# A change to a kernel

A Trainium2 kernel in raw Bass. Each change is traced through the code before it is run; then its result is given, and at the end why.

## The inputs

From the reference program:

~~~python
kernel_name = 'mk_cond_seq_d1_seqx_r2_4bd396'
~~~

The reference program's inputs, by name, type and shape:

~~~text
x: float32 [8, 1024, 512]
cond_1024: float32 [8, 512]
L0_cond_Wqkv: float32 [512, 1536]
L0_cond_Wproj: float32 [512, 512]
L0_cond_bproj: float32 [512]
L0_cond_W1: float32 [512, 2048]
L0_cond_b1: float32 [2048]
L0_cond_W2: float32 [2048, 512]
L0_cond_b2: float32 [512]
L0_cond_g1: float32 [512]
L0_cond_be1: float32 [512]
L0_cond_g2: float32 [512]
L0_cond_be2: float32 [512]
L0_cond_Wada: float32 [512, 3072]
L0_cond_bada: float32 [3072]
~~~

## The kernel

This version passes the check below. Parts that the changes do not touch are left out, as marked.

~~~python
from contextlib import ExitStack
import concourse.bass as bass
from concourse import mybir
ALU = mybir.AluOpType
ACT = mybir.ActivationFunctionType
AX_X = mybir.AxisListType.X
F32 = mybir.dt.float32
F32R = mybir.dt.float32r
P = 128
EPS = 1e-5
MASKED = -1e30
LOWEST = -3e38
GH = 4
HALF = 512
QUART = 256
NCH = 20
SLOTS = NCH // 2
BODY_STEPS = 2 * NCH
BODY_SLOTS = 2 * SLOTS
ERING = 8
SRING = 2
XB = 512
NXR = XB // P
AHEAD = 3
A_TURNS = 4
A_NV, A_NQK = 4, 8
# ... lines 27 to 31 left out
HIGH = (1, 0)
LOW = (0, 1)
QK_RING = 4
V_RING = 4
# ... lines 36 to 49 left out
RA = 256
OUT_LAG = 3
ATT_AT, ATT_SPLIT_AT, BASE_AT = 0, 1, 4
INVERT_AT = {5: 0, 9: 1, 14: 2, 15: 3}
PROJECT_AT = (5, 6)
RESIDUAL_AT = (6, 7)
# ... lines 56 to 64 stand in the diff
        for kt in range(2 * quarter + 2):
            q0 = max(QUART * quarter, P * kt)
            out.append((quarter, kt, q0, QUART * (quarter + 1) - q0))
    return out
MAXES = (
# ... lines 70 to 79 left out
NMX = len(MAXES)
# ... lines 81 to 83 left out
CHUNKS = score_chunks()
DIAG = [c for c, (_, kt, q0, _) in enumerate(CHUNKS) if q0 == P * kt]
DIAG_SLOTS = [i for i in range(SLOTS) if 2 * i in DIAG]
OTHER_SLOTS = [i for i in range(SLOTS) if i not in DIAG_SLOTS]
LAST_SLOT = {CHUNKS[2 * i][0]: i for i in DIAG_SLOTS}
# ... lines 89 to 104 left out
def wait(eng, sem, value):
    if isinstance(value, int) and value <= 0:
        return
    eng.wait_ge(sem, value)
def build(nc, x, cond, Wqkv, Wproj, bproj, W1, b1, W2, b2, g1, be1, g2, be2, Wada, bada, out):
    B, T, D = x.shape
    H, HD = 16, 32
    F = W1.shape[1]
    KT = D // P
    FT = F // P
    ROWS = B * T
    QK3 = 3 * D
    SCALE = float(HD) ** -0.5
    IPB = H // GH
    NIT = B * IPB
    NU = NIT // 2
    NXB = ROWS // XB
    NA = ROWS // RA
    NR = RA // P
    KTN = T // P
    assert NIT == NA == 32 and NXB == NU == 16 and KT == 4 and NR == 2 and T == 1024 and IPB == 4
    x_rows = x.rearrange("b t d -> (b t) d")
    out_rows = out.rearrange("b t d -> (b t) d")
    qk_dram = nc.dram_tensor("qk_split", (2, IPB, P, 2, ROWS), F32, kind="Internal").ap()
    v_dram = nc.dram_tensor("values", (ROWS, D), F32, kind="Internal").ap()
    o_dram = nc.dram_tensor("attended", (D, ROWS), F32, kind="Internal").ap()
    s_dram = nc.dram_tensor("sums", (H, ROWS), F32, kind="Internal").ap()
    mod_dram = nc.dram_tensor("modulation", (6, B, D), F32, kind="Internal").ap()
    with ExitStack() as keep:
        sems = {}
        def sem(name):
            if name not in sems:
                sems[name] = keep.enter_context(nc.semaphore(name))
            return sems[name]
        def sb(stack, name, shape, dt=F32):
            return stack.enter_context(nc.sbuf_tensor(name, shape, dt))
        def sb_full_low(stack, name, shape):
            with nc.sbuf_tensor(name + "_full", shape, F32) as full:
                pass
            return full, sb(stack, name + "_l", shape, F32R)
        def psum(stack, name, shape):
            return stack.enter_context(nc.psum_tensor(name, shape, F32))
        ident = sb(keep, "ident", [P, P])
        coef = sb(keep, "coef", [P, 4, B, KT])
        b1c = sb(keep, "b1c", [P, FT])
        gb = sb(keep, "gb", [P, 4, KT])
        power = sb(keep, "power", [P, NXR])
        att = ExitStack()
        wqkv_h = sb(att, "wqkv_h", [P, KT, QK3], F32R)
        wqkv, wqkv_l = sb_full_low(att, "wqkv", [P, KT, QK3])
        xin = sb(att, "xin", [P, NXR, D])
# ... lines 156 to 167 stand in the diff
        e = sb(att, "e", [P, ERING, GH, QUART])
        qst = sb(att, "qst", [P, 2, GH, HALF], F32R)
        es = sb(att, "es", [P, SRING, GH, QUART])
        xn_first = es[:].rearrange("p s h q -> p (s h q)").rearrange("p (r d) -> p r d", r=NXR)
        with ExitStack() as setup:
# ... lines 173 to 184 stand in the diff
        psS = psum(att, "psS", [P, GH, HALF])
        psT = psum(att, "psT", [P, 2, HALF])
        psA = psum(att, "psA", [P, 2, HALF])
        psO = psA[:, 0, :]
        att.close()
        mlp = ExitStack()
        NP1 = (F + D) * KT // 1024
        wa_h = sb(mlp, "w1p_h", [P, NP1, 1024], F32R)
        wa, wa_l = sb_full_low(mlp, "w1p", [P, NP1, 1024])
        w1_h, w1_l = (t[:, 0:KT * F // 1024].rearrange("p a b -> p (a b)").rearrange("p (k f) -> p k f", k=KT)
# ... lines 195 to 221 stand in the diff
        m_loaded = [sem(f"m_loaded{s}") for s in range(2)]
        max_loaded = [sem(f"max_loaded{s}") for s in range(2)]
        v_loaded = [sem(f"v_loaded{s}") for s in range(2)]
        qk_stored = [sem(f"qk_stored{s}") for s in range(QK_RING)]
        v_stored = [sem(f"v_stored{s}") for s in range(V_RING)]
        o_stored = [sem(f"o_stored{s}") for s in range(2)]
        A_NLO = A_NQK
        w1_v = W1.rearrange("(k p) (h f) -> p k h f", p=P, h=2)
        w2_v = W2.rearrange("(k p) d -> p k d", p=P)
        wp_v = Wproj.rearrange("(k p) d -> p k d", p=P)
# ... lines 232 to 239 stand in the diff
            i = u * 2 + ahead
            return i // IPB, i % IPB
# ... lines 242 to 262 left out
        def _(sp):
# ... lines 264 to 267 left out
                sp.dma_start(gb[:, n], v).then_inc(sem("small_loaded"), 16)
            sp.dma_start(b1c[:], b1).then_inc(sem("small_loaded"), 16)
# ... lines 270 to 288 left out
                  .then_inc(sem("mod_stored"), 16)
# ... lines 290 to 298 left out
                sp.wait_ge(sem("o_copied"), i * 4 + n + 1)
# ... lines 300 to 314 left out
                wait(sp, sem("scores_ready"),
                     u * (2 * BODY_STEPS) + (ahead - 1) * (2 * NCH) + (4 * (LAST_SLOT[p] + 1) if p else 0))
# ... lines 317 to 320 left out
                wait(sp, sem("scores_ready"), u * (2 * BODY_STEPS) + (ahead - 1) * (2 * NCH) + 4 * (LAST_SLOT[p] + 1))
# ... lines 322 to 324 left out
            def load_max(u, ahead):
# ... lines 326 to 329 left out
                wait(sp, sem("max_formed"), u * (2 * NMX) + (ahead - 1) * NMX)
                past(sp, "sp")
                for tile, kind in ((kmx, K), (qmx, Q)):
                    src = qk_dram[kind, hg, :, HIGH[kind]] if isinstance(u, int) else \
# ... lines 334 to 336 left out
            def load_v(u, ahead):
# ... lines 338 to 343 left out
                src = v_dram[bass.ds(b * T, T)].rearrange("(k p) c -> p k c", p=P)
# ... lines 345 to 348 left out
            for ia in range(2):
                for n in range(A_NV, A_ITEMS):
# ... lines 351 to 354 left out
                    if ia == 1 and n == A_NV + IPB:
                        store_modulation(2, 6)
                        sp.wait_ge(sem("mod_stored"), 32)
# ... lines 358 to 364 left out
                load_q(0, 0, p)
            load_max(0, 1)
# ... lines 367 to 372 stand in the diff
                if isinstance(u, int) and u == NU - 1:
                    src = wp_v[:, 2 * q:2 * q + 2]
                    dst = wa[:, n].rearrange("p (k d) -> p k d", k=2)
                else:
                    src = w1_v[:, bass.ds((u - PIECE_BODY) * 2 + q // 2, 1), q % 2].rearrange("p k f -> p (k f)")
                    dst = wa[:, bass.ds(n, 1)].rearrange("p a f -> p (a f)")
                sp.dma_start(dst, src).then_inc(sem(f"w1p_loaded{q}"), 16)
            def body(u, with_a, with_ln, after_a, pieces):
                last = isinstance(u, int) and u == NU - 1
                for s in range(BODY_STEPS):
# ... lines 383 to 400 left out
                    if item and item[1] >= A_NV:
                        a_store(*item)
                    if with_ln and s in LOAD_X_AT:
# ... lines 404 to 409 stand in the diff
            body(NU - AHEAD - 1, True, False, True, 0)
            body(NU - AHEAD, False, False, True, 4)
            body(NU - 2, False, False, False, 4)
            body(NU - 1, False, False, False, 2)
            o_store(NU - 1, 1, 2)
# ... lines 415 to 461 stand in the diff
            with sp.Fori(1, NA // 2 - 1) as uu:
                for par in range(2):
                    during(uu * 2 + par, par, True, True)
# ... lines 465 to 467 left out
            for par in range(2):
                sp.wait_ge(sem(f"out_stored{par}"), 16 * (NA // 2))
        @block.tensor
        def _(pe):
            pe.wait_ge(sem("ident_ready"), 1)
            pe.wait_ge(sem("silu_ready"), 1)
            for k in range(KT):
                mm = pe.transpose(psA[:, 0, k * B:(k + 1) * B], csb[:, 3, k * P:(k + 1) * P], ident[0:B, 0:B])
            mm.then_inc(sem("cond_turned"), 1)
            pe.wait_ge(sem("cond_copied"), 1)
            def modulation(first, end):
                for n in range(first, end + 1):
                    if n < end:
                        pe.wait_ge(sem(f"wada_loaded{n}"), 16)
                        wait(pe, sem("mod_ready"), n - 1)
                        for k in range(KT):
                            mm = pe.matmul(psT[0:B, n % 2, :], sT[:, k, :], wada[:, n, k, :],
                                           start=(k == 0), stop=(k == KT - 1))
                        mm.then_inc(sem("mod_formed"), 1)
                    if n > first:
                        pe.wait_ge(sem("mod_ready"), n)
                        for k in range(KT):
                            c = ((n - 1) * KT + k) * B
                            mm = pe.transpose(psS[:, int(n > 2), c:c + B], mod[:, n - 1, k * P:(k + 1) * P], ident[0:B, 0:B])
# ... lines 492 to 543 left out
                    wait(pe, sem("m_turned"), i)
# ... lines 545 to 551 left out
                mm.then_inc(sem("max_formed"), 1)
# ... lines 553 to 566 left out
                wait(pe, sem("exp_done"), u * (2 * BODY_STEPS) + (first - 1 if with_a or first < 3 else first - 2))
# ... lines 568 to 572 left out
                mm.then_inc(sem("scores_ready"), 1)
            def added_sums(u, t):
                h, i = divmod(t, SLOTS)
                pe.wait_ge(sem("added"), (u * 2 + h) * SLOTS + i + 1)
                past(pe, "pe")
                for hd in range(GH):
                    mm = pe.matmul(psO[HD * hd:HD * (hd + 1), QUART:2 * QUART], ones[:],
# ... lines 580 to 582 left out
            def values(u, t):
# ... lines 584 to 589 left out
                if CHUNKS[2 * i][1] == 0:
                    wait(pe, sem("o_copied"), it * 4 + 3 - CHUNKS[2 * i][0])
                if i in DIAG_SLOTS:
                    pe.wait_ge(sem("masked"), it * len(DIAG) + 2 * DIAG_SLOTS.index(i) + 2)
                else:
                    pe.wait_ge(sem("exp_done"), (u * BODY_STEPS + 2 * t + 2) * 2)
                past(pe, "pe")
                for d in range(2):
                    quarter, kt, q0, w = CHUNKS[2 * i + d]
                    c = q0 - QUART * quarter
                    for hd in range(GH):
                        mm = pe.matmul(psO[HD * hd:HD * (hd + 1), c:c + w], vst[:, h, kt, HD * hd:HD * (hd + 1)],
                                       e[:, (2 * t + d) % ERING, hd, 0:w], start=(kt == 0), stop=True,
                                       skip_group_check=True)
                if i in DIAG_SLOTS:
                    for hd in range(GH):
                        mm = pe.matmul(psO[HD * hd:HD * (hd + 1), QUART:QUART + P], ones[:],
                                       e[:, 2 * t % ERING, hd, 0:P], start=False, stop=True, skip_group_check=True)
                    pe.wait_ge(sem("added"), it * SLOTS + i + 1)
                    past(pe, "pe")
                    for hd in range(GH):
# ... lines 611 to 616 stand in the diff
                    h, r = divmod(s, NCH)
                    ahead = u == 0 and s == 0
# ... lines 619 to 638 left out
                        values(u, t - 1)
                    if late:
# ... lines 641 to 646 stand in the diff
                if ia == 0:
                    pe.wait_ge(sem("wqkv_lo"), KT // 2)
# ... lines 649 to 664 left out
            for u in range(1, NU - AHEAD - 1):
                body(u, True, True)
            body(NU - AHEAD - 1, True, False)
# ... lines 668 to 699 stand in the diff
            def mlp_out(u, m):
                if isinstance(u, int) and u == 0 and m % 2 == 0:
                    pe.wait_ge(sem("w2_lo"), m // 2 + 1)
                pe.wait_ge(sem("h_lo"), u * FT + m + 1)
                for r in range(NR):
# ... lines 705 to 711 stand in the diff
            def rows(u, par, prepare):
                for m in range(FT):
                    hidden(u, par, m)
                    if prepare:
                        if m in PROJECT_AT:
                            project(u + 1, 1 - par, PROJECT_AT.index(m))
                        if m == TURN2_AT:
                            turn2(u + 1)
                    if m >= OUT_LAG:
# ... lines 721 to 730 stand in the diff
                for par in range(2):
                    rows(uu * 2 + par, par, True)
            rows(NA - 2, 0, True)
# ... lines 734 to 737 left out
        def _(act):
            act.wait_ge(sem("cond_loaded"), 16)
            act.activation(csb[:, 1], csb[:, 0], ACT.Exp, scale=-1.0).then_inc(sem("cond_exp"), 1)
# ... lines 741 to 743 left out
            def a_modulate(ia, k, alone):
                b = ia // 2
                act.wait_ge(sem("a_turned"), ia * A_TURNS + k + 1)
                ca, cb = (coef[:, w, b, k:k + 1] if isinstance(ia, int) else
# ... lines 748 to 750 left out
            def a_copy(ia, n, alone):
                if n < A_NV:
                    wait(act, v_stored[n % V_RING], (ia * (A_NV // V_RING) + n // V_RING) * 16)
                    dst, src = vout[:, n % V_RING], psA[:, item_bank(n, alone), :]
                else:
                    m = n - A_NV
                    wait(act, qk_stored[m % QK_RING], (ia * (A_NQK // QK_RING) + m // QK_RING) * 16)
                    dst, src = qk_hl[:, m % QK_RING, LOW[m // IPB]], psA[:, item_bank(n, alone), :]
                act.wait_ge(sem("a_formed"), ia * A_ITEMS + n + 1)
                act.activation(dst, src, ACT.Copy).then_inc(sem("a_copied"), 1)
            def exps(u, s, with_a):
# ... lines 762 to 765 left out
                for hp in range(2):
                    act.wait_ge(sem("scores_ready"), (u * BODY_STEPS + s) * 2 + hp + 1)
                    act.activation(e[:, s % ERING, 2 * hp:2 * hp + 2, 0:w], score_bank(s, hp, with_a)[:, :, 0:w],
                                   ACT.Exp, scale=SCALE).then_inc(sem("exp_done"), 1)
            def o_copy(u, it, n):
                i = u * 2 + it
                wait(act, o_stored[n % 2], i * 64 + n // 2 * 32)
                act.wait_ge(sem("pv_done"), i * SLOTS + LAST_SLOT[3 - n] + 1)
                act.activation(o_sb[:, n % 2, :], psO, ACT.Copy).then_inc(sem("o_copied"), 1)
# ... lines 775 to 779 left out
            def v_store(ia, n):
                act.wait_ge(sem("a_copied"), ia * A_ITEMS + n + 1)
                past(act, "act")
                act.dma_start(v_dram[bass.ds(ia * XB + n * P, P)], vout[:, n]).then_inc(v_stored[n], 16)
            def place_max(u, ahead, half):
                wait(act, sem("scores_ready"),
                     u * (2 * BODY_STEPS) + (ahead - 1) * (2 * NCH) + 4 * (LAST_SLOT[2 * half] + 1))
                act.wait_ge(sem("m_turned"), u * 2 + ahead + 1)
# ... lines 788 to 793 stand in the diff
                    h, r = divmod(s, NCH)
                    exps(u, s, with_a)
# ... lines 796 to 804 left out
                        a_copy(u + AHEAD, item_ended(s), False)
                    if with_ln and s in TURN_AT:
# ... lines 807 to 812 stand in the diff
            act.wait_ge(sem("coef_ready"), 1)
            for k in range(A_TURNS):
# ... lines 815 to 826 left out
            body(NU - AHEAD - 1, True, False, True, 0)
            body(NU - AHEAD, False, False, True, 4)
# ... lines 829 to 852 stand in the diff
                act.activation(h_full[:, m % 4, :], psH[:, m % 4, 0:RA], ACT.Gelu, bias=b1c[:, m:m + 1])\
# ... lines 854 to 864 stand in the diff
                for par in range(2):
                    rows(uu * 2 + par, par, True)
            rows(NA - 2, 0, True)
            rows(NA - 1, 1, False)
        @block.vector
        def _(dve):
            dve.memset(mx[:], LOWEST).then_inc(sem("mx_set"), 1)
            dve.memset(kst[96:97].bitcast(F32), -1.0).then_inc(sem("kst_set"), 1)
# ... lines 873 to 877 left out
            dve.tensor_tensor(csb[:, 3], csb[:, 0], csb[:, 2], ALU.mult).then_inc(sem("silu_ready"), 1)
            def wqkv_low(k):
                dve.wait_ge(sem("wqkv_hi"), k + 1)
                dve.tensor_tensor(wqkv_l[:, k, :], wqkv[:, k, :], wqkv_h[:, k, :].bitcast(F32),
                                  ALU.subtract).then_inc(sem("wqkv_lo"), 1)
# ... lines 883 to 947 left out
                dve.wait_ge(sem("max_formed"), i * NMX + n + 1)
# ... lines 949 to 966 left out
                dve.tensor_copy(m_row[:], psS[0:GH * KTN, 0, 0:P]).then_inc(sem("m_turned"), 1)
# ... lines 968 to 996 left out
            dve.wait_ge(sem("small_loaded"), 5 * 16)
# ... lines 998 to 1035 left out
            def invert(u, k):
                dve.wait_ge(sem("o_loaded"), 5 * 16 * (u + 1))
                dve.reciprocal(oin[:, 1, k], oin[:, 1, k]).then_inc(sem("sums_inverted"), 1)
# ... lines 1039 to 1051 stand in the diff
                dve.tensor_tensor(bias1[:, 0], bias1[:, 0], gate1[:], ALU.mult).then_inc(sem("bias1_ready"), 1)
                dve.wait_ge(sem("bias1_ready"), u + 1)
                dve.wait_ge(sem("xc_loaded"), 16 * (u + 1))
                dve.tensor_tensor(xc[:], xc[:], bias1[:].to_broadcast([P, NR, D]), ALU.add)\
                   .then_inc(sem("xc_based"), 1)
            def residual(u, par, r):
                dve.wait_ge(sem("projected"), u * NR + r + 1)
                wait(dve, sem("y_added"), 2 * (u - 1) + r - 1)
                dve.tensor_tensor(tmp[:, r], psP[:, r], gate1[:], ALU.mult).then_inc(sem("gated"), 1)
                dve.wait_ge(sem("gated"), u * NR + r + 1)
# ... lines 1062 to 1072 stand in the diff
                    past(dve, "dve")
                    dve.bn_aggr(aggr2[:, r], stats2[:, r]).then_inc(sem("ln2_aggr"), 1)
                dve.wait_ge(sem("ln2_aggr"), u * NR + NR)
                dve.tensor_scalar_add(veps2[:], aggr2[:, :, 1], EPS).then_inc(sem("ln2_veps"), 1)
# ... lines 1077 to 1098 stand in the diff
                dve.tensor_copy(h_h[:, m % 4, :], h_full[:, m % 4, :]).then_inc(sem("h_hi"), 1)
            def finish(u, par):
# ... lines 1101 to 1112 stand in the diff
                if m == ATT_SPLIT_AT:
                    attended_split(u, par)
                if m == BASE_AT:
# ... lines 1116 to 1130 left out
            def rows(u, par, prepare, inverts):
# ... lines 1132 to 1137 left out
                    if inverts and m in INVERT_AT:
                        invert(u + 2, INVERT_AT[m])
            for k in range(KT):
# ... lines 1141 to 1149 stand in the diff
                for par in range(2):
                    rows(uu * 2 + par, par, True, True)
            rows(NA - 2, 0, True, False)
# ... lines 1153 to 1155 left out
        def _(pool):
            pool.memset(ident[:], 0.0).then_inc(sem("pool_set"), 1)
            pool.memset(mask_q[:], 0.0).then_inc(sem("pool_set"), 1)
            pool.memset(power[:], -0.5).then_inc(sem("pool_set"), 1)
# ... lines 1160 to 1177 left out
            def mask(u, s):
                if s % NCH in DIAG:
                    pool.wait_ge(sem("exp_done"), (u * BODY_STEPS + s) * 2 + 2)
                    past(pool, "pool")
                    at = e[:, s % ERING, :, 0:P]
                    pool.affine_select(out=at, in_=at, compare_op=ALU.is_ge, fill=0.0, base=0,
                                       pattern=[[0, GH], [1, P]], channel_multiplier=-1).then_inc(sem("masked"), 1)
            def add(u, t):
                h, i = divmod(t, SLOTS)
                first, second, to = e[:, 2 * t % ERING], e[:, (2 * t + 1) % ERING], es[:, i % SRING]
                if i in DIAG_SLOTS:
                    pool.wait_ge(sem("masked"), (u * 2 + h) * len(DIAG) + 2 * DIAG_SLOTS.index(i) + 2)
                    first, second, to = first[:, :, P:QUART], second[:, :, 0:P], to[:, :, 0:P]
                else:
                    pool.wait_ge(sem("exp_done"), (u * BODY_STEPS + 2 * t + 2) * 2)
                last = (i - SRING) % SLOTS
                if last in DIAG_SLOTS:
                    wait(pool, sem("pv_done"), u * BODY_SLOTS + t - SRING + 1)
                else:
                    wait(pool, sem("summed"), (u * 2 + h) * len(OTHER_SLOTS) + OTHER_SLOTS.index(last) + 1)
                past(pool, "pool")
                pool.tensor_tensor(to, first, second, ALU.add).then_inc(sem("added"), 1)
            def piece_low(u, q, part):
                n = (u - PIECE_BODY) * 4 + q
                cols = slice(part * 512, (part + 1) * 512)
# ... lines 1203 to 1208 stand in the diff
                    if s % 2 == 1:
                        add(u, s // 2)
                    item = ended(u, s - 1, with_a, after_a)
                    if item:
# ... lines 1213 to 1218 stand in the diff
                            piece_low(u, q, part)
            a_rstd(0)
            for k in (1, 3):
# ... lines 1222 to 1232 left out
                body(u, True, True, True, 0)
            body(NU - AHEAD - 1, True, False, True, 0)
# ... lines 1235 to 1262 stand in the diff
            rows(NA - 1, False)
_INS = ['x', 'cond_1024', 'L0_cond_Wqkv', 'L0_cond_Wproj', 'L0_cond_bproj', 'L0_cond_W1', 'L0_cond_b1',
# ... lines 1265 to 1288 left out
~~~

## The check

Each version is built for the chip and then run in the instruction-level simulator with its race detector on. The run must end, and the outputs must be finite and agree with the reference within bounds. A version can fail by a data race, a semaphore race, a deadlock, NaN or inf, wrong values, a read of memory that it has not written, or a refusal by the build. The simulator fills memory that was never written with NaN and refuses most reads of bytes that still belong to an earlier tile.

## Change 1, to the kernel above

~~~diff
--- before.py
+++ after.py
@@ -56,9 +56,13 @@
 STATS_AT, RSTD_AT, NORM_AT, TURN2_AT, REST_AT = 8, 9, 10, 11, 11
 ROWS_HI_AT, ROWS_LO_AT = 12, 13
 FINISH_AT = OUT_LAG - 1
+FIRST_LOAD_AT, FIRST_RELOAD_AT = 14, 30
+FIRST_PROJECT_AT, FIRST_TURN2_AT, FIRST_RSTD_AT, FIRST_MODULATE_AT = (25, 26), 35, 33, 37
+W2_SHIFT, W2_EARLY, W2_EARLY_AT = 4, 2, 36
 PIECE_BODY = 13
 PIECE_AT = {7: 0, 15: 1, 23: 2, 31: 3}
 PIECE_LOW_LAG = 2
+SMALL = sum(-(-n // 8) * 8 for n in (128, 32, 24, 8, 4, 4, 32, 64, 32, 128))
 def score_chunks():
     out = []
     for quarter in reversed(range(4)):
@@ -156,12 +160,6 @@
         xm_h = sb(att, "xm_h", [P, KT, XB], F32R)
         xm_l = sb(att, "xm_l", [P, KT, XB], F32R)
         qk_hl = sb(att, "qk_hl", [P, QK_RING, 2, XB])
-        mask_q = sb(att, "mask_q", [P, 1, 1, P])
-        sT = sb(att, "sT", [P, KT, B])
-        stats = sb(att, "stats", [P, NXR, 6])
-        aggr = sb(att, "aggr", [P, NXR, 2])
-        rstd = sb(att, "rstd", [P, NXR])
-        veps = sb(att, "veps", [P, NXR])
         vout = sb(att, "vout", [P, V_RING, D])
         with nc.sbuf_tensor("wada", [P, 6, KT, D], F32) as wada:
             pass
@@ -173,12 +171,18 @@
             bada_sb = sb(setup, "bada_sb", [B, 6, D])
             mod = sb(setup, "mod", [B, 6, D])
             csb = sb(setup, "csb", [B, 4, D])
-        kst = sb(att, "kst", [P, GH, T + QUART], F32R)
+        vst = sb(att, "vst", [P, 2, KTN, GH * HD])
         qmx = sb(att, "qmx", [P, 2, T], F32R)
         kmx = sb(att, "kmx", [P, 2, T], F32R)
-        vst = sb(att, "vst", [P, 2, KTN, GH * HD])
+        kst = sb(att, "kst", [P, GH, T + QUART], F32R)
+        o_sb = sb(att, "o_sb", [P, 2, HALF])
+        mask_q = sb(att, "mask_q", [P, 1, 1, P])
+        sT = sb(att, "sT", [P, KT, B])
+        stats = sb(att, "stats", [P, NXR, 6])
+        aggr = sb(att, "aggr", [P, NXR, 2])
+        rstd = sb(att, "rstd", [P, NXR])
+        veps = sb(att, "veps", [P, NXR])
         ones = sb(att, "ones", [P, HD])
-        o_sb = sb(att, "o_sb", [P, 2, HALF])
         mx = sb(att, "mx", [P, 2, GH, KTN])
         mxc = sb(att, "mxc", [P, 2, GH, KTN // 2])
         m_row = sb(att, "m_row", [GH * KTN, P], F32R)
@@ -195,27 +199,33 @@
                       for t in (wa_h, wa_l))
         wp_h, wp_l = (t[:, KT * F // 1024:NP1].rearrange("p a b -> p (a b)").rearrange("p (k d) -> p k d", k=KT)
                       for t in (wa_h, wa_l))
+        xc = sb(mlp, "xc", [P, NR, D])
+        gate1 = sb(mlp, "gate1", [P, D])
+        bias1 = sb(mlp, "bias1", [P, 1, D])
+        bias2 = sb(mlp, "bias2", [P, 1, D])
+        gate2_0 = sb(mlp, "gate2_0", [P, D])
+        tmp = sb(mlp, "tmp", [P, 2, D])
         w2_h = sb(mlp, "w2_h", [P, FT, D], F32R)
         w2_full, w2_l = sb_full_low(mlp, "w2", [P, FT, D])
+        x1_0 = sb(mlp, "x1_0", [P, NR, D])
         oin = sb(mlp, "oin", [P, 2, KT, RA])
-        a_h = sb(mlp, "a_h", [P, 2, KT, RA], F32R)
-        a_full, a_l = sb_full_low(mlp, "a", [P, 2, KT, RA])
-        xc = sb(mlp, "xc", [P, NR, D])
-        x1 = sb(mlp, "x1", [P, 2, NR, D])
-        gate1 = sb(mlp, "gate1", [P, D])
-        gate2 = sb(mlp, "gate2", [P, 2, D])
-        bias1 = sb(mlp, "bias1", [P, 1, D])
-        bias2 = sb(mlp, "bias2", [P, 1, D])
-        tmp = sb(mlp, "tmp", [P, 2, D])
+        a_h0 = sb(mlp, "a_h0", [P, KT, RA], F32R)
+        a_h1 = sb(mlp, "a_h1", [P, KT, RA], F32R)
+        a_full1, a_l1 = sb_full_low(mlp, "a1", [P, KT, RA])
+        x1_1 = sb(mlp, "x1_1", [P, NR, D])
         h_h = sb(mlp, "h_h", [P, 4, RA], F32R)
         h_full, h_l = sb_full_low(mlp, "h", [P, 4, RA])
+        gate2_1 = sb(mlp, "gate2_1", [P, 2, D])[:, 0]
+        sb(mlp, "beside", [P, SMALL])
+        a_full0, a_l0 = sb_full_low(mlp, "a0", [P, KT, RA])
+        a_h, a_full, a_l, x1, gate2 = (a_h0, a_h1), (a_full0, a_full1), (a_l0, a_l1), (x1_0, x1_1), (gate2_0, gate2_1)
         stats2 = sb(mlp, "stats2", [P, NR, 6])
         aggr2 = sb(mlp, "aggr2", [P, NR, 2])
         rstd2 = sb(mlp, "rstd2", [P, NR])
         veps2 = sb(mlp, "veps2", [P, NR])
+        psP = psum(mlp, "psP", [P, 2, D])
         psY = psum(mlp, "psY", [P, NR, D])
         psH = psum(mlp, "psH", [P, 4, D])
-        psP = psum(mlp, "psP", [P, 2, D])
         mlp.close()
         q_loaded = [sem(f"q_loaded{p}") for p in range(4)]
         k_loaded = [sem(f"k_loaded{p}") for p in range(4)]
@@ -232,8 +242,10 @@
         wq_v = Wqkv.rearrange("(k p) n -> p k n", p=P)
         wa_v = Wada.rearrange("(k p) n -> p k n", p=P)
         W2_PIECES = FT // 2
+        def w2_at(m):
+            return (m + W2_SHIFT) % FT
         def w2_piece(t, n):
-            return t[:, 2 * n:2 * n + 2, :]
+            return t[:, w2_at(2 * n):w2_at(2 * n) + 2, :]
         def past(eng, name):
             eng.sem_inc(sem(f"past_{name}"), 1)
         def group(u, ahead):
@@ -367,6 +379,54 @@
             load_v(0, 0)
             for n in range(A_NV, A_ITEMS):
                 a_store(AHEAD - 1, n)
+            def load_attended(u):
+                rows = bass.ds(u * RA, RA)
+                wait(sp, sem("att_ready"), u)
+                sp.dma_start(oin[:, 0], o_dram.rearrange("(k p) r -> p k r", p=P)[:, :, rows])\
+                  .then_inc(sem("o_loaded"), 16)
+                s_v = s_dram.rearrange("(k j) r -> j k r", j=GH)
+                for j in range(GH):
+                    sp.dma_start(oin[HD * j:HD * (j + 1), 1], s_v[j, :, rows].partition_broadcast(HD))\
+                      .then_inc(sem("o_loaded"), 16)
+            def load_gate(dst, m, u, done):
+                b = u // IPB
+                src = mod_dram[m, b] if isinstance(u, int) else \
+                    mod_dram[m, bass.ds(b, 1)].rearrange("a d -> (a d)")
+                sp.dma_start(dst, src.partition_broadcast(P)).then_inc(done, 16)
+            def load_x_gate(u):
+                wait(sp, sem("x1_based"), u)
+                load_gate(gate1[:], 2, u, sem("gate1_loaded"))
+                for dst, src in ((bias1[:, 0], bproj), (bias2[:, 0], b2)):
+                    sp.dma_start(dst, src.partition_broadcast(P)).then_inc(sem("gate1_loaded"), 16)
+                wait(sp, sem("turned2"), 2 * u)
+                sp.dma_start(xc[:], x_rows[bass.ds(u * RA, RA)].rearrange("(r p) d -> p r d", p=P))\
+                  .then_inc(sem("xc_loaded"), 16)
+            def load_gate2(u, par):
+                wait(sp, sem("y_added"), 2 * (u - 1) if not isinstance(u, int) or u > 0 else 0)
+                load_gate(gate2[par][:], 5, u, sem("gate2_loaded"))
+            def store_rows(u, par):
+                sp.wait_ge(sem("y_added"), 2 * u + 2)
+                sp.dma_start(out_rows[bass.ds(u * RA, RA)].rearrange("(r p) d -> p r d", p=P), x1[par][:])\
+                  .then_inc(sem(f"out_stored{par}"), 16)
+            def during(u, par, stores, loads):
+                if stores:
+                    store_rows(u - 1, 1 - par)
+                load_gate2(u + 1, 1 - par)
+                if loads:
+                    load_attended(u + 2)
+                    load_x_gate(u + 2)
+            def load_first():
+                for n in range(2):
+                    sp.wait_ge(o_stored[n], 64 * IPB)
+                sp.wait_ge(sem("max_formed"), NIT * NMX)
+                load_attended(0)
+                for n in range(QK_RING):
+                    sp.wait_ge(qk_stored[n], NXB * A_NQK // QK_RING * 16)
+                for n in range(V_RING):
+                    sp.wait_ge(v_stored[n], NXB * A_NV // V_RING * 16)
+                sp.wait_ge(sem("mod_stored"), 32)
+                load_x_gate(0)
+                load_gate2(0, 0)
             def load_piece(u, q):
                 n = (u - PIECE_BODY) * 4 + q
                 sp.wait_ge(sem("a_formed"), NXB * A_ITEMS)
@@ -404,6 +464,10 @@
                         load_x(u + AHEAD + 1, LOAD_X_AT.index(s))
                     if s in (1, 2, 3, 4) and s - 1 < pieces:
                         load_piece(u, s - 1)
+                    if last and s == FIRST_LOAD_AT:
+                        load_first()
+                    if last and s == FIRST_RELOAD_AT:
+                        load_attended(1)
             body(0, True, True, False, 0)
             with sp.Fori(1, NU - AHEAD - 1) as u:
                 body(u, True, True, True, 0)
@@ -415,47 +479,6 @@
             o_store(NU - 1, 1, 3)
             for n in range(2):
                 sp.wait_ge(o_stored[n], 64 * NIT)
-            def load_attended(u):
-                rows = bass.ds(u * RA, RA)
-                wait(sp, sem("att_ready"), u)
-                sp.dma_start(oin[:, 0], o_dram.rearrange("(k p) r -> p k r", p=P)[:, :, rows])\
-                  .then_inc(sem("o_loaded"), 16)
-                s_v = s_dram.rearrange("(k j) r -> j k r", j=GH)
-                for j in range(GH):
-                    sp.dma_start(oin[HD * j:HD * (j + 1), 1], s_v[j, :, rows].partition_broadcast(HD))\
-                      .then_inc(sem("o_loaded"), 16)
-            def load_gate(dst, m, u, done):
-                b = u // IPB
-                src = mod_dram[m, b] if isinstance(u, int) else \
-                    mod_dram[m, bass.ds(b, 1)].rearrange("a d -> (a d)")
-                sp.dma_start(dst, src.partition_broadcast(P)).then_inc(done, 16)
-            def load_x_gate(u):
-                wait(sp, sem("x1_based"), u)
-                load_gate(gate1[:], 2, u, sem("gate1_loaded"))
-                for dst, src in ((bias1[:, 0], bproj), (bias2[:, 0], b2)):
-                    sp.dma_start(dst, src.partition_broadcast(P)).then_inc(sem("gate1_loaded"), 16)
-                wait(sp, sem("turned2"), 2 * u)
-                sp.dma_start(xc[:], x_rows[bass.ds(u * RA, RA)].rearrange("(r p) d -> p r d", p=P))\
-                  .then_inc(sem("xc_loaded"), 16)
-            def load_gate2(u, par):
-                wait(sp, sem("y_added"), 2 * (u - 1) if not isinstance(u, int) or u > 0 else 0)
-                load_gate(gate2[:, par], 5, u, sem("gate2_loaded"))
-            def store_rows(u, par):
-                sp.wait_ge(sem("y_added"), 2 * u + 2)
-                sp.dma_start(out_rows[bass.ds(u * RA, RA)].rearrange("(r p) d -> p r d", p=P), x1[:, par])\
-                  .then_inc(sem(f"out_stored{par}"), 16)
-            def during(u, par, stores, loads):
-                if stores:
-                    store_rows(u - 1, 1 - par)
-                load_gate2(u + 1, 1 - par)
-                if loads:
-                    load_attended(u + 2)
-                    load_x_gate(u + 2)
-            load_attended(0)
-            sp.wait_ge(sem("mod_stored"), 32)
-            load_x_gate(0)
-            load_gate2(0, 0)
-            load_attended(1)
             load_x_gate(1)
             during(0, 0, False, True)
             during(1, 1, True, True)
@@ -611,6 +634,27 @@
                         mm = pe.matmul(psO[HD * hd:HD * (hd + 1), QUART + P:2 * QUART], ones[:],
                                        es[:, i % SRING, hd, 0:P], start=False, stop=True, skip_group_check=True)
                 mm.then_inc(sem("pv_done"), 1)
+            def project(u, par, r):
+                if isinstance(u, int) and u == 0 and r == 0:
+                    pe.wait_ge(sem("w1p_lo"), 2 * NP1)
+                    pe.wait_ge(sem("m_turned"), NIT)
+                pe.wait_ge(sem("att_lo"), u + 1)
+                wait(pe, sem("y2_done"), 2 * (u - 1) + r + 1 if not isinstance(u, int) or u > 0 else 0)
+                n = 0
+                for k in range(KT):
+                    for a, w in ((a_h, wp_h), (a_h, wp_l), (a_l, wp_h)):
+                        mm = pe.matmul(psP[:, r, :], a[par][:, k, r * P:(r + 1) * P], w[:, k, :],
+                                       start=(n == 0), stop=(n == 3 * KT - 1))
+                        n += 1
+                mm.then_inc(sem("projected"), 1)
+            def turn2(u):
+                pe.wait_ge(sem("xn2_ready"), u + 1)
+                for n in range(2):
+                    for k in range(2):
+                        for r in range(NR):
+                            mm = pe.transpose(psP[:, n, k * RA + r * P:k * RA + (r + 1) * P],
+                                              xc[:, r, (2 * n + k) * P:(2 * n + k + 1) * P], ident[:])
+                    mm.then_inc(sem("turned2"), 1)
             def body(u, with_a, with_ln):
                 last = isinstance(u, int) and u == NU - 1
                 for s in range(BODY_STEPS):
@@ -641,6 +685,10 @@
                         a_item(u + AHEAD, *at, False, with_ln)
                     if with_ln and s == TURN_AT[-1]:
                         a_turn(u + AHEAD + 1, A_TURNS - 1, False)
+                    if last and s in FIRST_PROJECT_AT:
+                        project(0, 0, FIRST_PROJECT_AT.index(s))
+                    if last and s == FIRST_TURN2_AT:
+                        turn2(0)
             for k in range(A_TURNS):
                 a_turn(0, k, True)
             for ia in range(AHEAD):
@@ -668,32 +716,18 @@
             for u in range(NU - AHEAD, NU):
                 body(u, False, False)
             values(NU - 1, BODY_SLOTS - 1)
-            def project(u, par, r):
-                pe.wait_ge(sem("att_lo"), u + 1)
-                wait(pe, sem("y2_done"), 2 * (u - 1) + r + 1 if not isinstance(u, int) or u > 0 else 0)
-                n = 0
-                for k in range(KT):
-                    for a, w in ((a_h, wp_h), (a_h, wp_l), (a_l, wp_h)):
-                        mm = pe.matmul(psP[:, r, :], a[:, par, k, r * P:(r + 1) * P], w[:, k, :],
-                                       start=(n == 0), stop=(n == 3 * KT - 1))
-                        n += 1
-                mm.then_inc(sem("projected"), 1)
-            def turn2(u):
-                pe.wait_ge(sem("xn2_ready"), u + 1)
-                for n in range(2):
-                    for k in range(2):
-                        for r in range(NR):
-                            mm = pe.transpose(psP[:, n, k * RA + r * P:k * RA + (r + 1) * P],
-                                              xc[:, r, (2 * n + k) * P:(2 * n + k + 1) * P], ident[:])
-                    mm.then_inc(sem("turned2"), 1)
             def hidden(u, par, m):
                 if m == 0:
                     pe.wait_ge(sem("rows_lo"), u + 1)
+                if isinstance(u, int) and u == 0 and m == 0:
+                    pe.wait_ge(sem("exp_done"), NU * BODY_STEPS * 2)
+                if isinstance(u, int) and u == 0 and m == 2:
+                    pe.wait_ge(sem("o_copied"), 4 * NIT)
                 wait(pe, sem("gelu_done"), u * FT + m - 3)
                 n = 0
                 for k in range(KT):
                     for w, a in ((w1_h, a_h), (w1_h, a_l), (w1_l, a_h)):
-                        mm = pe.matmul(psH[:, m % 4, 0:RA], w[:, k, m * P:(m + 1) * P], a[:, par, k, :],
+                        mm = pe.matmul(psH[:, m % 4, 0:RA], w[:, k, m * P:(m + 1) * P], a[par][:, k, :],
                                        start=(n == 0), stop=(n == 3 * KT - 1))
                         n += 1
                 mm.then_inc(sem("hidden_ready"), 1)
@@ -705,7 +739,7 @@
                     if m == 0:
                         wait(pe, sem("gated2"), 2 * u - 1 + r if not isinstance(u, int) or u > 0 else 0)
                     for n, (a, w) in enumerate(((h_h, w2_h), (h_h, w2_l), (h_l, w2_h))):
-                        mm = pe.matmul(psY[:, r, :], a[:, m % 4, r * P:(r + 1) * P], w[:, m, :],
+                        mm = pe.matmul(psY[:, r, :], a[:, m % 4, r * P:(r + 1) * P], w[:, w2_at(m), :],
                                        start=(m == 0 and n == 0), stop=(m == FT - 1 and n == 2),
                                        skip_group_check=True)
                 mm.then_inc(sem("mlp_done"), 1)
@@ -721,10 +755,6 @@
                         mlp_out(u, m - OUT_LAG)
                     elif not (isinstance(u, int) and u == 0):
                         mlp_out(u - 1, FT + m - OUT_LAG)
-            pe.wait_ge(sem("w1p_lo"), 2 * NP1)
-            for r in range(NR):
-                project(0, 0, r)
-            turn2(0)
             for par in range(2):
                 rows(par, par, True)
             with pe.Fori(1, NA // 2 - 1) as uu:
@@ -788,6 +818,22 @@
                 past(act, "act")
                 act.dma_start(qst[96:97, half].rearrange("a j q -> a (j q)").bitcast(F32),
                               m_row[16 * half:16 * half + 16, :].bitcast(F32)).then_inc(m_loaded[half], 16)
+            def modulate2(u, par):
+                b = u // IPB
+                for n in range(2):
+                    act.wait_ge(sem("turned2"), 2 * u + n + 1)
+                    for k in range(2):
+                        kk = 2 * n + k
+                        ca, cb = (coef[:, w, b, kk:kk + 1] if isinstance(u, int) else
+                                  coef[:, w, bass.ds(b, 1), kk] for w in (2, 3))
+                        a = act.activation(a_full[par][:, kk, :], psP[:, n, k * RA:(k + 1) * RA],
+                                           ACT.Identity, scale=ca, bias=cb)
+                    a.then_inc(sem("y2_done"), 1)
+            def w2_load(n):
+                act.dma_start(w2_piece(w2_full, n), w2_v[:, 2 * n:2 * n + 2, :]).then_inc(sem(f"w2_loaded{n}"), 16)
+            def w2_high(n):
+                act.wait_ge(sem(f"w2_loaded{n}"), 16)
+                act.activation(w2_piece(w2_h, n), w2_piece(w2_full, n), ACT.Copy).then_inc(sem("w2_hi"), 1)
             def body(u, with_a, with_ln, after_a, pieces):
                 last = isinstance(u, int) and u == NU - 1
                 for s in range(BODY_STEPS):
@@ -807,6 +853,14 @@
                         a_modulate(u + AHEAD + 1, TURN_AT.index(s), False)
                     if s in PIECE_AT and PIECE_AT[s] < pieces:
                         piece_high(u, PIECE_AT[s])
+                    if last and s == W2_EARLY_AT:
+                        act.wait_ge(sem("scores_ready"), (u * BODY_STEPS + NCH) * 2 + 4 * (LAST_SLOT[2] + 1))
+                        past(act, "act")
+                        for n in range(W2_EARLY):
+                            w2_load(n)
+                    if last and s == FIRST_MODULATE_AT:
+                        act.wait_ge(sem("small_loaded"), 5 * 16)
+                        modulate2(0, 0)
             for k in range(KT):
                 act.wait_ge(sem(f"wqkv_loaded{k}"), 16)
                 act.activation(wqkv_h[:, k, :], wqkv[:, k, :], ACT.Copy).then_inc(sem("wqkv_hi"), 1)
@@ -829,24 +883,11 @@
             body(NU - 2, False, False, False, 4)
             body(NU - 1, False, False, False, 2)
             o_copy(NU - 1, 1, 2)
+            act.wait_ge(sem("added"), NIT * SLOTS)
+            w2_high(0)
             o_copy(NU - 1, 1, 3)
-            for n in range(2):
-                act.wait_ge(o_stored[n], 64 * NIT)
-            for n in range(W2_PIECES):
-                if n == 0:
-                    act.wait_ge(sem("o_loaded"), 5 * 16)
-                act.dma_start(w2_piece(w2_full, n), w2_piece(w2_v, n)).then_inc(sem(f"w2_loaded{n}"), 16)
-            def modulate2(u, par):
-                b = u // IPB
-                for n in range(2):
-                    act.wait_ge(sem("turned2"), 2 * u + n + 1)
-                    for k in range(2):
-                        kk = 2 * n + k
-                        ca, cb = (coef[:, w, b, kk:kk + 1] if isinstance(u, int) else
-                                  coef[:, w, bass.ds(b, 1), kk] for w in (2, 3))
-                        a = act.activation(a_full[:, par, kk, :], psP[:, n, k * RA:(k + 1) * RA],
-                                           ACT.Identity, scale=ca, bias=cb)
-                    a.then_inc(sem("y2_done"), 1)
+            for n in range(W2_EARLY, W2_PIECES):
+                w2_load(n)
             def gelu(u, m):
                 wait(act, sem("mlp_done"), u * FT + m - 3)
                 act.wait_ge(sem("hidden_ready"), u * FT + m + 1)
@@ -854,11 +895,11 @@
                    .then_inc(sem("gelu_done"), 1)
             def rows(u, par, prepare):
                 for m in range(FT):
+                    if isinstance(u, int) and u == 0 and m % 2 == 1 and m + 1 < FT:
+                        w2_high((m + 1) // 2)
                     gelu(u, m)
                     if prepare and m == TURN2_AT:
                         modulate2(u + 1, 1 - par)
-            act.wait_ge(sem("small_loaded"), 5 * 16)
-            modulate2(0, 0)
             for par in range(2):
                 rows(par, par, True)
             with act.Fori(1, NA // 2 - 1) as uu:
@@ -1039,13 +1080,13 @@
             def attended(u, par):
                 dve.wait_ge(sem("sums_inverted"), KT * (u + 1))
                 wait(dve, sem("hidden_ready"), (u - 1) * FT if not isinstance(u, int) or u > 1 else 0)
-                dve.tensor_tensor(a_full[:, par], oin[:, 0], oin[:, 1], ALU.mult)\
+                dve.tensor_tensor(a_full[par][:], oin[:, 0], oin[:, 1], ALU.mult)\
                    .then_inc(sem("att_ready"), 1)
             def attended_split(u, par):
                 dve.wait_ge(sem("att_ready"), u + 1)
-                dve.tensor_copy(a_h[:, par], a_full[:, par]).then_inc(sem("att_hi"), 1)
+                dve.tensor_copy(a_h[par][:], a_full[par][:]).then_inc(sem("att_hi"), 1)
                 dve.wait_ge(sem("att_hi"), u + 1)
-                dve.tensor_tensor(a_l[:, par], a_full[:, par], a_h[:, par].bitcast(F32), ALU.subtract)\
+                dve.tensor_tensor(a_l[par][:], a_full[par][:], a_h[par][:].bitcast(F32), ALU.subtract)\
                    .then_inc(sem("att_lo"), 1)
             def base(u):
                 dve.wait_ge(sem("gate1_loaded"), 48 * (u + 1))
@@ -1062,11 +1103,11 @@
                 if r == 0:
                     dve.wait_ge(sem("xc_based"), u + 1)
                     wait(dve, sem(f"out_stored{par}"), (u // 2) * 16 if isinstance(u, int) else u * 8 - 8 * par)
-                dve.tensor_tensor(x1[:, par, r], xc[:, r], tmp[:, r], ALU.add).then_inc(sem("x1_step"), 1)
+                dve.tensor_tensor(x1[par][:, r], xc[:, r], tmp[:, r], ALU.add).then_inc(sem("x1_step"), 1)
             def statistics(u, par):
                 for r in range(NR):
                     dve.wait_ge(sem("x1_step"), u * NR + r + 1)
-                    dve.bn_stats(stats2[:, r], x1[:, par, r]).then_inc(sem("ln2_stats"), 1)
+                    dve.bn_stats(stats2[:, r], x1[par][:, r]).then_inc(sem("ln2_stats"), 1)
             def deviation(u):
                 for r in range(NR):
                     dve.wait_ge(sem("ln2_stats"), u * NR + r + 1)
@@ -1077,22 +1118,22 @@
             def norm(u, par):
                 dve.wait_ge(sem("ln2_rstd"), u + 1)
                 for r in range(NR):
-                    a = dve.tensor_scalar(xc[:, r], x1[:, par, r], aggr2[:, r, 0:1], rstd2[:, r:r + 1],
+                    a = dve.tensor_scalar(xc[:, r], x1[par][:, r], aggr2[:, r, 0:1], rstd2[:, r:r + 1],
                                           ALU.subtract, ALU.mult)
                 a.then_inc(sem("xn2_ready"), 1)
             def rest(u, par):
                 dve.wait_ge(sem("gate2_loaded"), 16 * (u + 1))
-                dve.tensor_tensor(bias2[:, 0], bias2[:, 0], gate2[:, par], ALU.mult).then_inc(sem("bias2_ready"), 1)
+                dve.tensor_tensor(bias2[:, 0], bias2[:, 0], gate2[par][:], ALU.mult).then_inc(sem("bias2_ready"), 1)
                 dve.wait_ge(sem("bias2_ready"), u + 1)
                 dve.wait_ge(sem("xn2_ready"), u + 1)
-                dve.tensor_tensor(x1[:, par], x1[:, par], bias2[:].to_broadcast([P, NR, D]), ALU.add)\
+                dve.tensor_tensor(x1[par][:], x1[par][:], bias2[:].to_broadcast([P, NR, D]), ALU.add)\
                    .then_inc(sem("x1_based"), 1)
             def rows_high(u, par):
                 dve.wait_ge(sem("y2_done"), 2 * u + 2)
-                dve.tensor_copy(a_h[:, par], a_full[:, par]).then_inc(sem("rows_hi"), 1)
+                dve.tensor_copy(a_h[par][:], a_full[par][:]).then_inc(sem("rows_hi"), 1)
             def rows_low(u, par):
                 dve.wait_ge(sem("rows_hi"), u + 1)
-                dve.tensor_tensor(a_l[:, par], a_full[:, par], a_h[:, par].bitcast(F32), ALU.subtract)\
+                dve.tensor_tensor(a_l[par][:], a_full[par][:], a_h[par][:].bitcast(F32), ALU.subtract)\
                    .then_inc(sem("rows_lo"), 1)
             def hidden_high(u, m):
                 dve.wait_ge(sem("gelu_done"), u * FT + m + 1)
@@ -1101,12 +1142,12 @@
                 dve.wait_ge(sem("mlp_done"), (u + 1) * FT)
                 for r in range(NR):
                     wait(dve, sem("x1_step"), u * NR + r + 1)
-                    dve.tensor_tensor(tmp[:, r], psY[:, r], gate2[:, par], ALU.mult).then_inc(sem("gated2"), 1)
+                    dve.tensor_tensor(tmp[:, r], psY[:, r], gate2[par][:], ALU.mult).then_inc(sem("gated2"), 1)
                 for r in range(NR):
                     dve.wait_ge(sem("gated2"), u * NR + r + 1)
                     if r == 0:
                         dve.wait_ge(sem("x1_based"), u + 1)
-                    dve.tensor_tensor(x1[:, par, r], x1[:, par, r], tmp[:, r], ALU.add).then_inc(sem("y_added"), 1)
+                    dve.tensor_tensor(x1[par][:, r], x1[par][:, r], tmp[:, r], ALU.add).then_inc(sem("y_added"), 1)
             def prepare_step(u, par, m):
                 if m == ATT_AT:
                     attended(u, par)
@@ -1141,9 +1182,10 @@
                 invert(0, k)
             for m in range(FT):
                 prepare_step(0, 0, m)
-                if m == BASE_AT:
+                if m == REST_AT:
                     for k in range(KT):
                         invert(1, k)
+            dve.wait_ge(sem("scores_ready"), NU * BODY_STEPS * 2)
             for par in range(2):
                 rows(par, par, True, True)
             with dve.Fori(1, NA // 2 - 1) as uu:
@@ -1203,6 +1245,9 @@
                 pool.wait_ge(sem("w1p_hi"), n + 1)
                 low(wa_l[:, bass.ds(n, 1), cols], wa[:, bass.ds(n, 1), cols], wa_h[:, bass.ds(n, 1), cols])\
                     .then_inc(sem("w1p_lo"), 1)
+            def rstd_2(u):
+                pool.wait_ge(sem("ln2_veps"), u + 1)
+                pool.tensor_tensor(rstd2[:], veps2[:], power[:, 0:NR], ALU.pow).then_inc(sem("ln2_rstd"), 1)
             def body(u, with_a, with_ln, after_a, pieces):
                 for s in range(BODY_STEPS):
                     mask(u, s)
@@ -1213,6 +1258,8 @@
                         a_low(*item)
                     if with_ln and s == LN_AGGR_AT:
                         a_rstd(u + AHEAD + 1)
+                    if isinstance(u, int) and u == NU - 1 and s == FIRST_RSTD_AT:
+                        rstd_2(0)
                     for part in range(2):
                         q = PIECE_AT.get(s - PIECE_LOW_LAG - 2 * part)
                         if q is not None and q < pieces:
@@ -1235,28 +1282,20 @@
             body(NU - AHEAD, False, False, True, 4)
             body(NU - 2, False, False, False, 4)
             body(NU - 1, False, False, False, 2)
-            def w2_split(n):
-                pool.wait_ge(sem(f"w2_loaded{n}"), 16)
-                pool.tensor_scalar(w2_piece(w2_h, n), w2_piece(w2_full, n), 1.0, 1.0, ALU.mult, ALU.mult)\
-                    .then_inc(sem("w2_hi"), 1)
+            def w2_low(n):
                 pool.wait_ge(sem("w2_hi"), n + 1)
                 low(w2_piece(w2_l, n), w2_piece(w2_full, n), w2_piece(w2_h, n)).then_inc(sem("w2_lo"), 1)
-            def rstd_2(u):
-                pool.wait_ge(sem("ln2_veps"), u + 1)
-                pool.tensor_tensor(rstd2[:], veps2[:], power[:, 0:NR], ALU.pow).then_inc(sem("ln2_rstd"), 1)
             def hidden_low(u, m):
                 pool.wait_ge(sem("h_hi"), u * FT + m + 1)
                 low(h_l[:, m % 4, :], h_full[:, m % 4, :], h_h[:, m % 4, :]).then_inc(sem("h_lo"), 1)
             def rows(u, prepare):
                 for m in range(FT):
                     hidden_low(u, m)
+                    if isinstance(u, int) and u == 0 and m % 2 == 1 and m + 1 < FT:
+                        w2_low((m + 1) // 2)
                     if prepare and m == RSTD_AT:
                         rstd_2(u + 1)
-            for n in range(W2_PIECES // 2):
-                w2_split(n)
-            rstd_2(0)
-            for n in range(W2_PIECES // 2, W2_PIECES):
-                w2_split(n)
+            w2_low(0)
             rows(0, True)
             with pool.Fori(1, NA - 1) as u:
                 rows(u, True)
~~~

### Trace

1. Hunks in order.
   - Constants: step numbers for the last body, `W2_SHIFT`, `SMALL`.
   - Attention SBUF order changes: `vst`, `qmx`, `kmx`, `kst`, `o_sb`, then the small tiles.
   - MLP SBUF order changes, parity tiles become separate tensors, and `psP` moves to banks 0-1.
   - `w2_at` rotates the W2 rows.
   - SP: the load helpers move up; `load_first` runs at step 14 and `load_attended(1)` at 30 of body 15.
   - PE: `project(0)` at 25/26, `turn2(0)` at 35, new waits in `project` and `hidden`.
   - ACT: early W2 loads at 36, `modulate2(0,0)` at 37, `w2_high`.
   - DVE: `invert(1)` moves to `REST_AT`, plus a wait on `scores_ready`.
   - Pool: `rstd_2(0)` at 33, and `w2_low` replaces `w2_split`.

2. Attention offsets in bytes per partition, after the kept tiles, with KT=4, B=8 and F taken as 2048. `wqkv_h` 0, `wqkv_l` 24576, `xin` 49152, `xm_h` 57344, `xm_l` 65536, `qk_hl` 73728, `vout` 90112, `e` 98304, `qst` 131072, `es` 147456, `vst` 155648, `qmx` 163840, `kmx` 172032, `kst` 180224, `o_sb` 200704, small tiles 204800. `SMALL` is 128+32+24+8+8+8+32+64+32+128 = 464 words, 1856 bytes, ending at 206656.

3. MLP offsets. `w1p_h` 0, `w1p_l` 40960, `xc` 81920, `gate1` 86016, `bias1` 88064, `bias2` 90112, `gate2_0` 92160, `tmp` 94208, `w2_h` 98304, `w2_l` 131072, `x1_0` 163840, `oin` 167936, `a_h0` 176128, `a_h1` 180224, `a_l1` 184320, `x1_1` 188416, `h_h` 192512, `h_l` 196608, `gate2_1` 200704, `beside` 204800, `a_l0` 206656, statistics 210752 to 210912. Kept tiles are 512+512+64+64+32 = 1184, so the end is 212096. The Trainium skill's SBUF page gives about 208 KiB usable. It fits by about 700 bytes.

4. Does the moved attention layout disturb setup? `bada_sb` is at 155648, `mod` at 167936, `csb` at 180224 to 188416. `kst[96:97]` is set on partition 96 while `csb` uses partitions 0-7. Loads into `vst` come after SP passes `mod_stored` at 32, which follows the modulation work. `csb` is consumed before `cond_turned`. The `wada` overlay on `e` and `qst` keeps its relative position. Nothing collides.

5. Can `load_first` overwrite live data? `oin` covers the second half of `qmx` and the first half of `kmx`; `sp.wait_ge(sem("max_formed"), NIT * NMX)` covers their last PE reads. `xc`, `gate1` and `bias1` lie in `qk_hl`: each `qk_stored` must reach 16*8/4*16 = 512, the final count. `bias2` and `gate2_0` lie in `vout`: `v_stored` must reach 256, also final. DRAM: rows 0-511 belong to batch 0, items 0-3; `o_stored[n]` at 64*4 covers both stores, and the ACT waits on `o_stored` in `o_copy` have passed that count long before.

6. Does blocking SP at step 14 close a cycle? It needs the last item's maxima, which must precede that item's scores at step 20. Their exact step is in lines left out. Loads for the second half issued after step 14 are not needed by PE before step 20, so only an input of the maxima loaded later would close a cycle, and no printed line shows one. At step 30 `load_attended(1)` waits `att_ready` 1, which DVE supplies from the step 14 loads.

7. The chain through PE, DVE, Pool and ACT. `project` at 25 needs `w1p_lo` 20: pieces are 4+4+2 = 10, with two halves each, the last low parts at Pool steps 17 and 19. DVE then does residual, statistics and `ln2_veps`; Pool at 33 needs exponentials of step 33 and its `add(16)` needs `pv_done` only through slot 14 of the body, both before PE step 35. PE at 35 waits `xn2_ready`, which needs that `rstd_2`. ACT waits `turned2` at 37, after PE 35. No edge points backwards. `invert(1)` now comes after `rest`, its data already requested by SP.

8. PSUM: `psP` takes banks 0-1, formerly `psS` 0-1. Do last-body scores use them? `score_bank` is left out. The printed waits give a ring of three halves without A work, and `hidden` waits for all `exp_done` before bank 4 and `o_copied` 128 before bank 6, which fits scores outside banks 0-1 in that mode. `project` waits `m_turned` 32, the last DVE read of `psS` bank 0. The reuse by `turn2` follows `xn2_ready`, after both residual reads; `project(1)` waits `y2_done`. In the MLP part banks 2-3 are written only by `mlp_out`, after the wait on `m_turned` 32. No conflict is shown, but this is the least visible point.

9. Early W2. Piece 0 is rows 4-5, piece 1 rows 6-7: 139264 to 147456, exactly `qst` half 1. Quarters run 3,2,1,0, so `LAST_SLOT[2]` is 6 and the wait is 28 scores into the last item; half 1 holds quarters 2 and 3, as `place_max` confirms. Pieces 2-7 cover `es`, `vst` and `qst` half 0, and are issued after `o_copy(..., 3)`, which needs the last `pv_done`, and after `added` 320.

10. `w2_high(0)` writes `w2_h` rows 4-5, 106496 to 110592, which is `e` slot 2. Its last tenant is chunk 34, slot 7 of the item; `o_copy(..., 2)` waits through slot 8. Pool readers are covered by `added`. Later pieces follow the last `pv_done`.

11. W2 order. ACT makes pieces 1-7 at m=1,3,...,13 and Pool's `w2_low` follows at the same m. PE's `mlp_out(0,2)` runs at m=5 and needs `w2_lo` 2, produced at Pool m=1; `mlp_out(0,14)` runs at `rows(1)` m=1 and needs 8, produced at m=13. Loader and matmul use the same `w2_at`; pairs start even, so 2n+4 mod 16 never splits. `low` is still in place over `w2_full`, after `w2_hi`.

12. The removed ACT wait on `o_stored` stood ahead of the W2 loads; W2 does not overlap `o_sb`. `gate2_1` does, and SP loads it in `during(0, ...)`, after `o_stored` reaches 64*NIT. `a_h1`, `x1_1` and `h_h` over `kst` are written by DVE after `scores_ready` 1280; `h_full` is written by ACT after `hidden_ready`, behind all scores in PE order. `a_h0` follows `o_loaded`, hence `max_formed`. `x1_0` follows `projected`, behind the maxima on PE.

13. `gate2_1` is an access pattern sliced again with `[:]`, as `psO` is sliced; legal. The FP32R copy by ACT matches `wqkv_h`.

14. Forecast: every printed overlay has a closing wait. The riskiest new access is `project(0)` writing banks 0-1 during the last body, closed by `m_turned` 32 provided scores there use other banks. A pass is expected, with residual doubt on that bank map and the thin space margin.

Verdict before the run: it passes the check (chance of passing: 80 in 100).

### Result

The version passed the check. It also gave the right result on a Trainium2 chip.

## Why change 1 passed

A near version failed with a data race:

~~~text
RaceCondition: Single-core race (core 0)
WRITE(a0_full) without proper synchronization with prior op READ(m_row) that updates m_loaded1 to 512, but this WRITE only waited on m_loaded1 >= 496. The prior op is SDMA packets on HWDGE queue of Activation (qActDynamicHW) engines 0,1,2,3,4,5,6,7,8,9,10,11,12,13,14,15 (#126 on engine 0).
Prior Instruction I-20947 : ACT DMACopy out=[dt.float32@qst_set+395264:[[4096, 1], [128, 16], [1, 128]]] in=[dt.float32@m_row_set+2048:[[128, 16], [1, 1], [1, 128]]] queue=qActDynamicHW mode=Copy oob_is_err=True cce_op=AluOpType.bypass single_packet=False ant_dge_precooked=False  update:S[m_loaded1]+=16
[cut]
~~~

From that version to this one:

~~~diff
--- before.py
+++ after.py
@@ -63,5 +63,5 @@
 PIECE_AT = {7: 0, 15: 1, 23: 2, 31: 3}
 PIECE_LOW_LAG = 2
-SMALL = 128 + 32 + 24 + 8 + 4 + 4 + 32 + 64 + 32 + 128
+SMALL = sum(-(-n // 8) * 8 for n in (128, 32, 24, 8, 4, 4, 32, 64, 32, 128))
 def score_chunks():
     out = []
~~~

The tightest place is the boundary between `m_row` and `a_full0`. `a_full0` is written early, by `attended(0, 0)`, while the last body still runs, so in this kernel it is kept past every small attention tile. `sb(mlp, "beside", [P, SMALL])` reserves that room.

In the passing version `SMALL` rounds each tile up to 8 words: 464 words, 1856 bytes. From 204800, `beside` ends at 206656, exactly where `m_row` ends.

The near version summed the raw sizes to 456 words, 1824 bytes. `rstd` and `veps` have 4 words each but take 32-byte slots, so `a0_full` began at 206624, over the last 32 bytes of `m_row`.

The message names that pair. The DMA in `place_max` reads partitions 16-31 of `m_row` into `qst` half 1 and brings `m_loaded1` to 512 (32 items × 16). The `a0_full` write had waited only for 496, item 31 of 32. That write is likely `attended(0, 0)`: it waits on `sums_inverted`, which implies nothing about the last `m_loaded1`.

The deciding rule is that memory written early by a compute engine needs either no overlap with what a DMA on an HWDGE queue still reads or a completion wait. It comes from the message. The 32-byte rounding is shown by the corrected `SMALL` line and fits the message.

The trace in hindsight. The forecast was right. Steps 2 and 3 decided it: `m_row` ends and `a_l0` begins at 206656. No step joins those numbers or asks what orders the early write of `a_full0`; step 12 omits that tile.

Step 7 is false in "`add(16)` needs `pv_done`". It handles item slot 6, so `last` is 4, and `DIAG_SLOTS` is 3, 6, 8, 9. The wait is therefore on `summed`, at 31·6 + 4 = 190.

Step 6 rested on the left-out placement of the maxima, and step 8 on the left-out `score_bank`. The pass settles both doubts for the simulator run, and the correct chip run supports them. The 212096-byte total was accepted.

To carry over. When a placeholder tile keeps an early-written buffer clear of older live tiles, sum the older tiles at their rounded slot sizes and compare the end and start in bytes. If they overlap even by 32 bytes, look for a wait on the last reader's completion, a DMA's included.
